# Ordering waits on the score buffers of the GAT edge passes, and gate increments ahead of the sync-queue transfers

A Trainium2 kernel in raw Bass, reviewed for correctness before it was run.

## The reference

~~~python
import numpy as np
import jax
import jax.numpy as jnp
def _softmax(x, axis=-1):
    return jax.nn.softmax(x, axis=axis)
def _gelu(x):
    return jax.nn.gelu(x, approximate=True)
def _silu(x):
    return jax.nn.silu(x)
def _sigmoid(x):
    return jax.nn.sigmoid(x)
def _layernorm(x, axis=-1, eps=1e-05):
    m = jnp.mean(x, axis=axis, keepdims=True)
    v = jnp.var(x, axis=axis, keepdims=True)
    return (x - m) / jnp.sqrt(v + eps)
def _scatter_add(tgt, idx, src, axis=0):
    return tgt.at[idx].add(src)
def _segment_sum(src, seg, n):
    return jax.ops.segment_sum(src, seg, n)
kernel_name = 'mk_gnn_preln_d2_gnn_r64_813fa7'
def setup_inputs(seed: int=0):
    np.random.seed(seed)
    _w = jnp.asarray
    def _rec_inputs():
        import jax
        import jax.numpy as jnp
        _gk = jax.random.key(seed)
        x = -0.0003713 + 1 * jax.random.normal(jax.random.fold_in(_gk, 1), (100000, 128), jnp.float32)
        src = jax.random.randint(jax.random.fold_in(_gk, 2), (50000,), 0, 100000, jnp.int32)
        dst = jax.random.randint(jax.random.fold_in(_gk, 3), (50000,), 0, 100000, jnp.int32)
        _o = jnp.argsort(dst, stable=True)
        src = src[_o]
        dst = dst[_o]
        edge_attr_16 = 0.000254156 + 0.999948 * jax.random.normal(jax.random.fold_in(_gk, 11), (50000, 16), jnp.float32)
        return (x, src, dst, edge_attr_16)
    x, src, dst, edge_attr_16 = _rec_inputs()
    def _L0_gnn_setup():
        import jax, jax.numpy as jnp
        import numpy as np
        NEG_SLOPE = 0.2
        EPS = 1e-16
        N_NODES = 100000
        N_EDGES = 25000
        CHANNELS = 128
        M_LAYERS = 3
        def _gat_conv(x, src, dst, W, a_src, a_dst, b, n_nodes):
            h = x @ W
            s = h @ a_src
            d = h @ a_dst
            e = s[src] + d[dst]
            e = jnp.where(e > 0, e, NEG_SLOPE * e)
            e_max = jax.ops.segment_max(e, dst, num_segments=n_nodes)
            e_max = jnp.where(jnp.isfinite(e_max), e_max, 0.0)
            w = jnp.exp(e - e_max[dst])
            denom = jax.ops.segment_sum(w, dst, num_segments=n_nodes)
            alpha = w / (denom[dst] + EPS)
            out = jax.ops.segment_sum(alpha[:, None] * h[src], dst, num_segments=n_nodes)
            return out + b
        key = jax.random.key(seed)
        k1, k2, k3, k4, k5 = jax.random.split(key, 5)
        x = jax.random.normal(k1, (N_NODES, CHANNELS), dtype=jnp.float32)
        edge_index = jax.random.randint(k2, (2, N_EDGES), 0, N_NODES, dtype=jnp.int64)
        Ws = jax.random.normal(k3, (M_LAYERS, CHANNELS, CHANNELS), dtype=jnp.float32) / np.sqrt(CHANNELS)
        att_src = jax.random.normal(k4, (M_LAYERS, CHANNELS), dtype=jnp.float32) / np.sqrt(CHANNELS)
        att_dst = jax.random.normal(k5, (M_LAYERS, CHANNELS), dtype=jnp.float32) / np.sqrt(CHANNELS)
        bias = jnp.zeros((M_LAYERS, CHANNELS), dtype=jnp.float32)
        return {'x': x, 'edge_index': edge_index, 'Ws': Ws, 'att_src': att_src, 'att_dst': att_dst, 'bias': bias}
    _L0_gnn_all = _L0_gnn_setup()
    _L0_gnn_in = {k: v for k, v in _L0_gnn_all.items() if k in ('Ws', 'att_src', 'att_dst', 'bias')}
    del _L0_gnn_all
    def _L1_gnn_setup():
        import jax, jax.numpy as jnp
        import numpy as np
        N, E, H, DE = (50000, 12500, 128, 16)
        BN_EPS = 1e-05
        def _bn_eval(h, g, b, rm, rv):
            return g * (h - rm) * jax.lax.rsqrt(rv + BN_EPS) + b
        def _gin_layer(x, ei, ea, p, concat):
            enc_w, enc_b, w1, b1, g, be, rm, rv, w2, b2 = p
            ee = ea @ enc_w + enc_b
            src = x[ei[1]]
            h = jnp.concatenate([src, ee], axis=1) if concat else src + ee
            agg = jax.ops.segment_sum(h, ei[0], num_segments=x.shape[0])
            h = agg @ w1 + b1
            h = jax.nn.relu(_bn_eval(h, g, be, rm, rv))
            return h @ w2 + b2
        key = jax.random.key(seed)
        ks = jax.random.split(key, 32)
        d = {'x': jax.random.normal(ks[0], (N, H), jnp.float32), 'edge_index': jax.random.randint(ks[1], (2, E), 0, N, jnp.int64 if jax.config.jax_enable_x64 else jnp.int32), 'edge_attr': jax.random.normal(ks[2], (E, DE), jnp.float32), 'self_loop_index': 0, 'self_loop_type': 1, 'enc_w0': jax.random.normal(ks[3], (DE, H), jnp.float32) * 0.1, 'enc_b0': jax.random.normal(ks[4], (H,), jnp.float32) * 0.1, 'w1_0': jax.random.normal(ks[5], (H, 2 * H), jnp.float32) * 0.05, 'b1_0': jax.random.normal(ks[6], (2 * H,), jnp.float32) * 0.05, 'g0': jax.random.normal(ks[7], (2 * H,), jnp.float32), 'be0': jax.random.normal(ks[8], (2 * H,), jnp.float32) * 0.1, 'rm0': jax.random.normal(ks[9], (2 * H,), jnp.float32) * 0.1, 'rv0': jax.random.uniform(ks[10], (2 * H,), jnp.float32, 0.5, 1.5), 'w2_0': jax.random.normal(ks[11], (2 * H, H), jnp.float32) * 0.05, 'b2_0': jax.random.normal(ks[12], (H,), jnp.float32) * 0.05, 'enc_w': jax.random.normal(ks[13], (2, DE, H), jnp.float32) * 0.1, 'enc_b': jax.random.normal(ks[14], (2, H), jnp.float32) * 0.1, 'w1': jax.random.normal(ks[15], (2, 2 * H, 2 * H), jnp.float32) * 0.05, 'b1': jax.random.normal(ks[16], (2, 2 * H), jnp.float32) * 0.05, 'g': jax.random.normal(ks[17], (2, 2 * H), jnp.float32), 'be': jax.random.normal(ks[18], (2, 2 * H), jnp.float32) * 0.1, 'rm': jax.random.normal(ks[19], (2, 2 * H), jnp.float32) * 0.1, 'rv': jax.random.uniform(ks[20], (2, 2 * H), jnp.float32, 0.5, 1.5), 'w2': jax.random.normal(ks[21], (2, 2 * H, H), jnp.float32) * 0.05, 'b2': jax.random.normal(ks[22], (2, H), jnp.float32) * 0.05}
        return d
    _L1_gnn_all = _L1_gnn_setup()
    _L1_gnn_in = {k: v for k, v in _L1_gnn_all.items() if k in ('enc_w0', 'enc_b0', 'w1_0', 'b1_0', 'g0', 'be0', 'rm0', 'rv0', 'w2_0', 'b2_0', 'enc_w', 'enc_b', 'w1', 'b1', 'g', 'be', 'rm', 'rv', 'w2', 'b2')}
    del _L1_gnn_all
    return {'x': x, 'src': src, 'dst': dst, 'edge_attr_16': edge_attr_16, 'L0_gnn_Ws': _L0_gnn_in['Ws'], 'L0_gnn_att_src': _L0_gnn_in['att_src'], 'L0_gnn_att_dst': _L0_gnn_in['att_dst'], 'L0_gnn_bias': _L0_gnn_in['bias'], 'L1_gnn_enc_w0': _L1_gnn_in['enc_w0'], 'L1_gnn_enc_b0': _L1_gnn_in['enc_b0'], 'L1_gnn_w1_0': _L1_gnn_in['w1_0'], 'L1_gnn_b1_0': _L1_gnn_in['b1_0'], 'L1_gnn_g0': _L1_gnn_in['g0'], 'L1_gnn_be0': _L1_gnn_in['be0'], 'L1_gnn_rm0': _L1_gnn_in['rm0'], 'L1_gnn_rv0': _L1_gnn_in['rv0'], 'L1_gnn_w2_0': _L1_gnn_in['w2_0'], 'L1_gnn_b2_0': _L1_gnn_in['b2_0'], 'L1_gnn_enc_w': _L1_gnn_in['enc_w'], 'L1_gnn_enc_b': _L1_gnn_in['enc_b'], 'L1_gnn_w1': _L1_gnn_in['w1'], 'L1_gnn_b1': _L1_gnn_in['b1'], 'L1_gnn_g': _L1_gnn_in['g'], 'L1_gnn_be': _L1_gnn_in['be'], 'L1_gnn_rm': _L1_gnn_in['rm'], 'L1_gnn_rv': _L1_gnn_in['rv'], 'L1_gnn_w2': _L1_gnn_in['w2'], 'L1_gnn_b2': _L1_gnn_in['b2']}
def reference(x, src, dst, edge_attr_16, L0_gnn_Ws, L0_gnn_att_src, L0_gnn_att_dst, L0_gnn_bias, L1_gnn_enc_w0, L1_gnn_enc_b0, L1_gnn_w1_0, L1_gnn_b1_0, L1_gnn_g0, L1_gnn_be0, L1_gnn_rm0, L1_gnn_rv0, L1_gnn_w2_0, L1_gnn_b2_0, L1_gnn_enc_w, L1_gnn_enc_b, L1_gnn_w1, L1_gnn_b1, L1_gnn_g, L1_gnn_be, L1_gnn_rm, L1_gnn_rv, L1_gnn_w2, L1_gnn_b2):
    import jax
    import jax.numpy as jnp
    def _L0_gnn_ref(x, edge_index, Ws, att_src, att_dst, bias):
        import jax, jax.numpy as jnp
        import numpy as np
        NEG_SLOPE = 0.2
        EPS = 1e-16
        N_NODES = 100000
        N_EDGES = 25000
        CHANNELS = 128
        M_LAYERS = 3
        def _gat_conv(x, src, dst, W, a_src, a_dst, b, n_nodes):
            h = x @ W
            s = h @ a_src
            d = h @ a_dst
            e = s[src] + d[dst]
            e = jnp.where(e > 0, e, NEG_SLOPE * e)
            e_max = jax.ops.segment_max(e, dst, num_segments=n_nodes)
            e_max = jnp.where(jnp.isfinite(e_max), e_max, 0.0)
            w = jnp.exp(e - e_max[dst])
            denom = jax.ops.segment_sum(w, dst, num_segments=n_nodes)
            alpha = w / (denom[dst] + EPS)
            out = jax.ops.segment_sum(alpha[:, None] * h[src], dst, num_segments=n_nodes)
            return out + b
        n = x.shape[0]
        loop = jnp.arange(n, dtype=edge_index.dtype)
        src = jnp.concatenate([edge_index[0], loop])
        dst = jnp.concatenate([edge_index[1], loop])
        for m in range(Ws.shape[0]):
            x = x + jax.nn.sigmoid(_gat_conv(x, src, dst, Ws[m], att_src[m], att_dst[m], bias[m], n))
        return x
    def _L1_gnn_ref(x, edge_index, edge_attr, self_loop_index, self_loop_type, enc_w0, enc_b0, w1_0, b1_0, g0, be0, rm0, rv0, w2_0, b2_0, enc_w, enc_b, w1, b1, g, be, rm, rv, w2, b2):
        import jax, jax.numpy as jnp
        import numpy as np
        N, E, H, DE = (50000, 12500, 128, 16)
        BN_EPS = 1e-05
        def _bn_eval(h, g, b, rm, rv):
            return g * (h - rm) * jax.lax.rsqrt(rv + BN_EPS) + b
        def _gin_layer(x, ei, ea, p, concat):
            enc_w, enc_b, w1, b1, g, be, rm, rv, w2, b2 = p
            ee = ea @ enc_w + enc_b
            src = x[ei[1]]
            h = jnp.concatenate([src, ee], axis=1) if concat else src + ee
            agg = jax.ops.segment_sum(h, ei[0], num_segments=x.shape[0])
            h = agg @ w1 + b1
            h = jax.nn.relu(_bn_eval(h, g, be, rm, rv))
            return h @ w2 + b2
        n = x.shape[0]
        loops = jnp.arange(n, dtype=edge_index.dtype)
        ei = jnp.concatenate([edge_index, jnp.stack([loops, loops])], axis=1)
        sl_attr = jnp.zeros((n, edge_attr.shape[1]), edge_attr.dtype)
        sl_attr = sl_attr.at[:, self_loop_index].set(jnp.asarray(self_loop_type, edge_attr.dtype))
        ea = jnp.concatenate([edge_attr, sl_attr], axis=0)
        p0 = (enc_w0, enc_b0, w1_0, b1_0, g0, be0, rm0, rv0, w2_0, b2_0)
        h = jax.nn.relu(_gin_layer(x, ei, ea, p0, concat=False))
        for i in range(2):
            pi = tuple((a[i] for a in (enc_w, enc_b, w1, b1, g, be, rm, rv, w2, b2)))
            h = _gin_layer(h, ei, ea, pi, concat=True)
            if i < 1:
                h = jax.nn.relu(h)
        return h
    edge_index = jnp.stack([src, dst])
    h = jnp.maximum(_layernorm(x, axis=-1), 0.0)
    x = x + _L0_gnn_ref(h, edge_index, L0_gnn_Ws, L0_gnn_att_src, L0_gnn_att_dst, L0_gnn_bias)
    h = jnp.maximum(_layernorm(x, axis=-1), 0.0)
    x = x + _L1_gnn_ref(h, edge_index, edge_attr_16, 0, 1, L1_gnn_enc_w0, L1_gnn_enc_b0, L1_gnn_w1_0, L1_gnn_b1_0, L1_gnn_g0, L1_gnn_be0, L1_gnn_rm0, L1_gnn_rv0, L1_gnn_w2_0, L1_gnn_b2_0, L1_gnn_enc_w, L1_gnn_enc_b, L1_gnn_w1, L1_gnn_b1, L1_gnn_g, L1_gnn_be, L1_gnn_rm, L1_gnn_rv, L1_gnn_w2, L1_gnn_b2)
    return x
_drawn_inputs = setup_inputs
def setup_inputs(seed=0):
    import zlib
    import numpy as np
    out = dict(_drawn_inputs(seed))
    spreads = {'L0_gnn_bias': (0.0, 0.536)}
    factors = {'L0_gnn_att_src': 16.738,
     'L0_gnn_att_dst': 200.0,
     'L1_gnn_enc_w0': 8.0,
     'L1_gnn_enc_b0': 8.0,
     'L1_gnn_w1_0': 5.524,
     'L1_gnn_b1_0': 44.921,
     'L1_gnn_g0': 5.715,
     'L1_gnn_be0': 43.669,
     'L1_gnn_rm0': 21.404,
     'L1_gnn_rv0': 8.0,
     'L1_gnn_w2_0': 5.063,
     'L1_gnn_b2_0': 200.0,
     'L1_gnn_enc_b': 9.778,
     'L1_gnn_b1': 13.559,
     'L1_gnn_rm': 9.057,
     'L1_gnn_rv': 7.385,
     'L1_gnn_b2': 2.9,
     'L1_gnn_enc_w': 4.408,
     'L1_gnn_be': 2.677}
    for name, (base, spread) in spreads.items():
        noise = np.random.default_rng([zlib.crc32(name.encode()), seed]).standard_normal(out[name].shape)
        drawn = base * np.exp(spread * noise) if base else spread * noise
        out[name] = jnp.asarray(drawn.astype(out[name].dtype))
    for name, factor in factors.items():
        out[name] = (out[name] * factor).astype(out[name].dtype)
    return out
~~~

## The kernel before

This version failed with a data race:

~~~text
RaceCondition: Single-core race (core 0)
WRITE(bDT) without proper synchronization with prior op READ(bDT) which is DVE instruction #4430, but this WRITE is only synchronized with DVE instructions through #4428.
Prior Instruction I-11247 : DVE TensorCopy wait:S[q_dt]>=1 out=[dt.float32@SC_set:[[1568, 128], [392, 3], [1, 8]]] in=[dt.float32@bDT_set:[[24, 128], [1, 24]]]  update:S[q_d]++1
Current Instruction I-11249 : DVE TENSOR_TENSOR_REDUCE wait:S[q_g1]>=256 out=[dt.float32@bTL_set:[[1024, 128], [1, 128]], dt.float32@bDT_set:[[24, 128], [1, 1]]] in=[dt.float32@bXs_set+1024:[[2048, 128], [1, 128]], dt.float32@VR_set:[[768, 128], [1, 128]], 0, 1] isa_opcode=174 verify=True op_name=TENSOR_TENSOR_REDUCE rd1_en=True subdim=0 shape=CustomDveShape.TTSS imm2=0.0 row=1 perf_max=0 stateful=False 
~~~

Parts that the change does not touch are left out, as marked.

~~~python
from contextlib import ExitStack
import concourse.bass as bass
from concourse import mybir
ALU = mybir.AluOpType
ACT = mybir.ActivationFunctionType
F32 = mybir.dt.float32
I32 = mybir.dt.int32
BF16 = mybir.dt.bfloat16
P = 128
J = 4
TN = P * J
U = 8
M = 3
BIG = 1e30
EPS_LN = 1e-5
EPS_BN = 1e-5
EPS_SM = 1e-16
SLOPE = 0.2
C = 128
H = 256
DE = 16
EA = DE + 1
A_PARTS = (0, 0, 0, 1, 1, 2)
W_PARTS = (0, 1, 2, 0, 1, 0)
KA = EA * len(A_PARTS)
NQ_BLOCKS = 4
def gnn_program(nc, x, src, dst, attr, Ws, a_src, a_dst, gat_b, enc_w0, enc_b0, w1_0, b1_0, g_0, be_0, rm_0,
                rv_0, w2_0, b2_0, enc_w, enc_b, w1, b1, g, be, rm, rv, w2, b2, out):
    N = x.shape[0]
    E = src.shape[0]
    NT = -(-N // TN)
    NT += -NT % 4
    LAST = N - TN
    R = -(-E // (P * U))
    R += 1 - R % 2
    ET = R * U
    ETP = ET + 2 * U
    SLF = NQ_BLOCKS * P
    NB_ = NQ_BLOCKS
    EB = ET // NB_
    NR = (NT + 1) * TN
    TRASH = NR - P
    SKIP = 2 * N
    assert EB * NB_ == ET and EB <= P and R >= 7 and NT >= 16
    KP = (R - 4) // 4
    def dram(name, shape, dt=F32):
        return nc.dram_tensor(name, shape, dt, kind="Internal").ap()
# ... lines 48 to 52 left out
    AW = [C + EA, C, C]
# ... lines 54 to 64 left out
    with ExitStack() as ctx:
        def sb(name, shape, dt=F32):
            return ctx.enter_context(nc.sbuf_tensor(name, shape, dt))
        def sem(name):
            return ctx.enter_context(nc.semaphore(name))
        def sems(name, n):
            return [sem(f"{name}{k}") for k in range(n)]
        ps = [ctx.enter_context(nc.psum_tensor(f"ps{k}", [P, 512], F32)) for k in range(8)]
# ... lines 73 to 81 left out
        W = sb("W", [P, M, C])
# ... lines 83 to 85 left out
        ENC = sb("ENC", [EA, M, C])
        ENCT = sb("ENCT", [P, M, EA])
        EP = sb("EP", [EA, M, H])
        EPP = sb("EPP", [EA, 3, M, H], BF16)
        EPS = sb("EPS", [KA, M, H], BF16)
        BN = sb("BN", [P, 5, M, 2])
        BNS = sb("BNS", [P, M, 2])
        BNT = sb("BNT", [P, M, 2])
        B2 = sb("B2", [P, M, C])
        GBC = sb("GBC", [P, M])
        GB = sb("GB", [P, M, C])
        AR = sb("AR", [P, 2, M, C])
        VC = sb("VC", [P, 2 * M])
        VR = sb("VR", [P, 2 * M, C])
# ... lines 100 to 102 left out
        SC = sb("SC", [P, 4, ET])
# ... lines 104 to 106 left out
        ENDS = sb("ENDS", [1, 3, EB])
        CARRY = sb("CARRY", [1, EB + 1])
        COL = sb("COL", [P, 2])
        IDX = sb("IDX", [P, 7, ETP], I32)
        NEED = sb("NEED", [1, R], I32)
# ... lines 112 to 116 left out
        s_v = sem("s_v")
        s_gate = sem("s_gate")
        s_need = sem("s_need")
        n_idx = [0]
# ... lines 121 to 142 left out
        NW = len(weight_loads)
# ... lines 144 to 164 left out
        NA = NT // 2
# ... lines 166 to 196 left out
        RS = [(R + 1) // 2, R // 2]
# ... lines 198 to 209 left out
        q_sp = sems("q_sp", 2)
        q_gi, q_dt, q_d, q_ind = [sem(n) for n in ["q_gi", "q_dt", "q_d", "q_ind"]]
        k_v, k_p = sem("k_v"), sem("k_p")
        y_v, y_p = sem("y_v"), sem("y_p")
        z_v, z_p, z_a = sem("z_v"), sem("z_p"), sem("z_a")
        YV, YP = 6, 6
        ZV, ZP, ZA = 15, 12, 2
# ... lines 217 to 219 left out
        l_st = sems("l_st", 2)
        (p_fe, p_fl, p_kt, p_A, p_dg, p_ag, p_ev, p_c, p_cw, p_ce, p_rw, p_z, p_sg, p_o, p_oi, p_dt, p_dc,
         p_y, p_bs, p_bs2, p_mv, p_ve, p_rs, p_nr, p_nn) = [sem(n) for n in [
             "p_fe", "p_fl", "p_kt", "p_A", "p_dg", "p_ag", "p_ev", "p_c", "p_cw", "p_ce", "p_rw", "p_z", "p_sg", "p_o",
             "p_oi", "p_dt", "p_dc", "p_y", "p_bs", "p_bs2", "p_mv", "p_ve", "p_rs", "p_nr", "p_nn"]]
        s_zero = sem("s_zero")
        s_eps = sem("s_eps")
# ... lines 227 to 292 left out
        def inside(i):
            return not isinstance(i, int) or 0 <= i < R
        def past(i):
            return not isinstance(i, int) or i >= 0
        def by_block(cl):
            return cl.rearrange("p (i b) -> p b i", b=NB_)
        @block.sync
        def _(sp):
# ... lines 301 to 332 left out
            def tile_of(t):
                if isinstance(t, int) and (t + 1) * TN > N:
                    return last_tile
                return lambda buf: node_tile(t, buf)
            def stores_before(s, p, k):
                if isinstance(p, int) and 2 * p + k >= N // TN:
                    for kk in range(2):
                        sp.wait_ge(s[kk], 16 * (p + 1 + (kk < k)))
# ... lines 341 to 345 left out
            def set_stores_before(s, p, q, k):
                if isinstance(p, int) and 2 * p + k >= N // TN:
                    for st in range(2):
                        for kk in range(2):
# ... lines 350 to 356 left out
            def a_pair(p, q, n, first, last):
                if not first and not last:
                    for k in range(2):
                        sp.wait_ge(a_y, 2 * (p - 1) + k + 1)
                        sp.wait_ge(a_xc[2 * (1 - q) + k], 16 * (n + q + 1))
                        sp.dma_start(aX[:, 2 * (1 - q) + k, :, :], tile_of(2 * p + 2 + k)(x)).then_inc(a_x[2 * (1 - q) + k], 16)
                for k in range(2):
                    sp.wait_ge(a_x[2 * q + k], 16 * (n + 1))
                    set_stores_before(a_xc, p, q, k)
                    sp.dma_start(tile_of(2 * p + k)(xh_d[:, 0:C]), aX[:, 2 * q + k, :, :]).then_inc(a_xc[2 * q + k], 16)
                for m, (o, s) in enumerate(((x1_d, a_s1), (x2_d, a_s2))):
                    for k in range(2):
                        stores_before(s, p, k)
                        sp.wait_ge(a_o, 4 * p + 2 * m + k + 1)
                        sp.dma_start(tile_of(2 * p + k)(o), aO[:, k, m, :, :]).then_inc(s[k], 16)
                    if m == 0 and not (isinstance(p, int) and p < 2):
                        yg_out(p - 2, q)
                if not last:
                    h0_out(p + 1)
            for t in range(4):
                sp.dma_start(aX[:, t, :, :], node_tile(t, x)).then_inc(a_x[t], 16)
            sp.wait_ge(s_setup, 1)
            for g, q in enumerate(W_PARTS):
                sp.dma_start(EPS[g * EA:(g + 1) * EA, :, :], EPP[:, q, :, :]).then_inc(s_eps, 16)
            h0_out(0)
            a_rounds(sp, a_pair, NA - 4)
            yg_out(NA - 2, 0)
            yg_out(NA - 1, 1)
            with sp.Fori(0, R) as i:
                sp.dma_start(ind_d[bass.ds(i, 1), :, :].rearrange("o u (g n) -> (o u g) n", g=2),
                             zeros[0:2 * U, 0:U * P // 2]).then_inc(q_ind, 16)
            sp.wait_ge(k_v, 6)
            sp.wait_ge(q_ind, 16 * R)
            with nc.allow_non_contiguous_dma(reason="rows of every second partition"):
                for u in range(U):
                    sp.dma_start(ind_d[:, u, u * P:(u + 1) * P],
                                 slF[u // NB_:EB:U // NB_, (u % NB_) * P:(u % NB_ + 1) * P]).then_inc(q_ind, 16)
            def zero_tile(m, b, t):
                sp.dma_start(agg_d[m][b][bass.ds(t * TN, TN), :].rearrange("(p j) c -> p (j c)", j=J),
                             zeros[:, 0:J * AW[m]]).then_inc(s_zero, 16)
            def by_round(buf, i):
                return buf[bass.ds(i * P, P), :].rearrange("p (u c) -> p u c", u=U)
            each = (NT + 1) // R
            for m in range(M):
                def p1_round(i, s, n, m=m):
                    sp.wait_ge(q_g[s], 16 * U * row_sets(m, s, n))
                    sp.dma_start(by_round(xs_d, i), bXs[:, s, :, :]).then_inc(q_sp[s], 16)
                    if m == 0:
                        sp.dma_start(by_round(xhc_d, i), bXd[:, s, :, :]).then_inc(q_sp[s], 16)
                    for b in range(2):
                        for t in range(each):
                            zero_tile(m, b, i * each + t)
                b_rounds(sp, p1_round)
                for b in range(2):
                    for t in range(each * R, NT + 1):
                        zero_tile(m, b, t)
                def load_rows_of(i, rr, m=m):
                    s = rr % 2
                    sp.dma_start(bXs[:, s, :, :], by_round(xs_d, i)).then_inc(l_in[s], 16)
                    own = [xhc_d, x1c_d, x2c_d][m]
                    rows = by_round(own, i)[:, :, C:2 * C] if m == 0 else by_round(own, i)
                    sp.dma_start(pXd[:, rr, :, :], rows).then_inc(l_in[s], 16)
                def p2_round(i, rr, h, m=m):
                    s, r = rr % 2, m * R + i
                    if inside(i + 1):
                        if past(i - 1):
                            sp.wait_ge(p_ag, 2 * r)
                        if past(i - 3):
                            sp.wait_ge(p_o, 2 * (r - 2))
                        load_rows_of(i + 1, (rr + 1) % 4)
                    if inside(i):
                        if past(i - 2):
                            sp.wait_ge(p_rw, 2 * (r - 1))
                        sp.dma_start(pIN[:, s, :], ind_d[bass.ds(i, 1), :, :].rearrange("o u n -> (o u) n")
                                     ).then_inc(l_ix[s], 16)
                        if m == M - 1:
                            if past(i - 2):
                                sp.wait_ge(p_y, i - 1)
                            sp.dma_start(pXR[:, s, :, :], by_round(xhc_d, i)[:, :, 0:C]).then_inc(l_xr[s], 16)
                    if inside(i - 1) and m < M - 1:
                        sp.wait_ge(p_o, 2 * r)
                        sp.dma_start(by_round([x1c_d, x2c_d][m], i - 1), bOs[1 - s][:, :, 0:C]).then_inc(l_st[1 - s], 16)
                sp.wait_ge(q_d, (m + 1) * R)
                for s in range(2):
                    sp.wait_ge(q_sp[s], 16 * row_sets(m, s, RS[s] - 1))
                    if m:
                        sp.wait_ge(l_st[s], 16 * m * RS[s])
                if m == 0:
                    sp.wait_ge(q_ind, 16 * (R + U))
                load_rows_of(0, 0)
                p_rounds(sp, p2_round)
            def attrs(r, t0):
                for u in range(U):
                    left = E - (t0 + u) * P
                    if left > 0:
                        k = min(P, left)
                        sp.dma_start(dG[0:k, u, C:C + DE], attr[(t0 + u) * P:(t0 + u) * P + k, :]).then_inc(d_at, 16)
                    else:
                        sp.sem_inc(d_at, 16)
            def attr_round(r):
                sp.dma_start(dG[:, :, C:C + DE],
                             attr[bass.ds(r * (U * P), U * P), :].rearrange("(u p) c -> p u c", p=P)
                             ).then_inc(d_at, 16 * U)
            sp.wait_ge(s_dclr, 1)
            attr_round(0)
            with sp.Fori(1, R - 1) as i:
                sp.wait_ge(d_acc, U * i)
                attr_round(i)
            sp.wait_ge(d_acc, U * (R - 1))
            sp.wait_ge(d_at, 16 * U * (R - 1))
            attrs(R - 1, (R - 1) * U)
            for m in range(M):
                n0 = m * NT
                into = [g1_d, g2_d, out][m]
                def load_rows(k, t, m=m):
                    pick = tile_of(t)
                    own = pick(yg_d)[:, :, C:2 * C] if m == 0 else pick([None, g1_d, g2_d][m])
                    sp.dma_start(eG[:, k, :, :], own).then_inc(e_in[k], 16)
                    for b in range(2):
                        sp.dma_start(eA[:, k, b, :, 0:AW[m]], pick(agg_d[m][b])).then_inc(e_in[k], 16)
                def load_ea(k, t):
                    sp.dma_start(eET[:, k, :], eaT_d[bass.ds(t, 1), :, :].rearrange("o r n -> (o r) n")
                                 ).then_inc(e_et[k], 16)
                def load_y(k, t):
                    sp.dma_start(eY[:, k, :, :], tile_of(t)(yg_d)[:, :, 0:C]).then_inc(e_yi[k], 16)
                def e_out(p, more, m=m, n0=n0, into=into):
                    for k in range(2):
                        if isinstance(p, int) and 2 * p + k >= N // TN:
                            for kk in range(2):
                                sp.wait_ge(e_st[kk], 16 * (m * NA + p + 1 + (kk < k)))
# ... lines 487 to 506 left out
                if m:
                    def message_load(i, s, n, m=m):
                        sp.wait_ge(f_st[s], 16 * ((m - 1) * RS[s] + n + 1))
                        if not isinstance(i, int) or i > 1:
                            sp.wait_ge(d_acc, U * (m * R + i - 1))
                        sp.dma_start(message_slot(s), message_rows(i)).then_inc(f_ld[s], 16)
# ... lines 513 to 536 left out
        def _(pool):
# ... lines 538 to 571 left out
            def a_rstd(n, k, w):
                pool.wait_ge(a_mv, n)
                pool.sem_inc(s_gate, 1)
                pool.tensor_scalar(aVE[:, k, w, :], aMV[:, k, w, :, 1], EPS_LN, None, ALU.add).then_inc(a_pv, 1)
                pool.wait_ge(a_pv, n)
# ... lines 577 to 596 left out
            for m in range(M):
                def p1_gather(i, s, n, m=m):
                    if not isinstance(i, int) or i > 1:
                        pool.wait_ge(q_d, m * R + i - 1)
                        pool.wait_ge(q_sp[s], 16 * row_sets(m, s, n - 1))
                    pool.wait_ge(q_gi, m * R + i + 1)
                    pool.sem_inc(s_gate, 1)
                    for u in range(U):
                        pool.indirect_dma_start(bXs[:, s, u, :], None, gat_src[m],
# ... lines 606 to 615 left out
                def p2_scatter(i, s, m=m):
                    wid = 2 * C if m == M - 1 else C
                    pool.wait_ge(p_oi, m * R + i + 1)
                    for u in range(U):
                        if m == M - 1:
                            pool.wait_ge(p_nn, U * i + u + 1)
                        elif u % 4 == 0:
                            pool.wait_ge(p_o, 2 * (m * R + i) + u // 4 + 1)
                        pool.sem_inc(s_gate, 1)
                        pool.indirect_dma_start(gat_out[m], bass.IndirectOffsetOnAxis(ap=bOI[:, s, u:u + 1], axis=0),
                                                bOs[s][:, u, 0:wid], None, bounds_check=n_last,
                                                oob_is_err=False).then_inc(b_sc[s], 16)
                def p2_round(i, rr, h, m=m):
# ... lines 629 to 633 left out
                    if inside(i - 1):
                        pool.wait_ge(p_mv, i)
                        pool.sem_inc(s_gate, 1)
                        pool.tensor_scalar(bRS[:, 0, :], bMV[:, :, 1], EPS_LN, None, ALU.add).then_inc(p_ve, 1)
                        pool.wait_ge(p_ve, i)
# ... lines 639 to 653 left out
            def d_gather(r, u):
                if not isinstance(r, int) or r > 0:
                    pool.wait_ge(d_acc, U * (r - 1) + u + 1)
                pool.wait_ge(d_gi, r + 1)
                pool.sem_inc(s_gate, 1)
                pool.indirect_dma_start(dG[:, u, 0:C], None, gin_in[0],
                                        bass.IndirectOffsetOnAxis(ap=dGI[:, u:u + 1], axis=0),
                                        bounds_check=lim2, oob_is_err=False).then_inc(d_g[u], 16)
            def d_add(r, u):
                pool.wait_ge(d_oi, r + 1)
                pool.wait_ge(d_o, U * r + u + 1)
                if not isinstance(r, int) or U * r + u >= 2:
                    pool.wait_ge(d_a[u % 2], 16 * ((U // 2) * r + u // 2))
                pool.sem_inc(s_gate, 1)
                add_rows(0, u, dOI[:, u:u + 1])
            LAG = 3
# ... lines 670 to 682 left out
            for m in range(1, M):
                f0 = [(m - 1) * RS[s] for s in range(2)]
                def messages_out(i, s, n, f0=f0):
                    pool.wait_ge(f_g[s], 16 * U * (f0[s] + n + 1))
                    pool.sem_inc(s_gate, 1)
                    pool.dma_start(message_rows(i), fX[:, s, :, 0:C]).then_inc(f_st[s], 16)
                def messages_in(i, s, n, m=m, f0=f0):
                    if not isinstance(i, int) or i > 1 or m > 1:
                        pool.wait_ge(f_st[s], 16 * (f0[s] + n))
                    pool.sem_inc(s_gate, 1)
                    pool.tensor_copy(fGI[:, s, :], IDX[:, 1, bass.ds(i * U, U)]).then_inc(f_gi, 1)
                    rows_of = pool.value_load(NEED[0:1, bass.ds(i, 1)], min_val=0, max_val=16 * NA)
                    for k in range(2):
                        pool.wait_ge(e_st[k], rows_of + 16 * ((m - 1) * NA + 2))
                    pool.wait_ge(f_gi, (m - 1) * R + i + 1)
                    pool.sem_inc(s_gate, 1)
                    for u in range(U):
                        pool.indirect_dma_start(fX[:, s, u, 0:C], None, gin_in[m],
                                                bass.IndirectOffsetOnAxis(ap=fGI[:, s, u:u + 1], axis=0),
                                                bounds_check=n_last, oob_is_err=False).then_inc(f_g[s], 16)
                    if not isinstance(i, int) or i > 0:
                        messages_out(i - 1, 1 - s, n - 1 + s)
                b_rounds(pool, messages_in)
                messages_out(R - 1, 0, R // 2)
                def f_add(i, s, n, m=m):
                    r = m * R + i
                    for b in range(2):
                        if m > 1 or not isinstance(i, int) or i > 1:
                            pool.wait_ge(d_a[b], 16 * (U // 2) * (r - 1))
                    pool.sem_inc(s_gate, 1)
                    pool.tensor_copy(fOI[:, s, :], IDX[:, 6, bass.ds(i * U, U)]).then_inc(f_oi, 1)
                    pool.wait_ge(f_oi, (m - 1) * R + i + 1)
                    for u in range(U):
                        pool.wait_ge(d_o, U * r + u + 1)
                        pool.wait_ge(d_a[u % 2], 16 * ((U // 2) * r + u // 2))
                        pool.sem_inc(s_gate, 1)
                        add_rows(m, u, fOI[:, s, u:u + 1])
                b_rounds(pool, f_add)
        @block.scalar
        def _(act):
# ... lines 723 to 743 left out
            def a_pair(p, q, n, first, last):
                c = 2 if first else 4 * p
                for m in range(M):
                    for k in range(2):
# ... lines 748 to 750 left out
                        if m:
                            act.wait_ge(a_bk, 2 * M * p + 2 * (m - 1) + k + 1)
                            act.wait_ge([a_s1, a_s2][m - 1][k], 16 * (p + 1))
                            act.copy(aO[:, k, m - 1, :, :], ps[4 + k][:, :].rearrange("p (j c) -> p j c", j=J)
                                     ).then_inc(a_o, 1)
                    if m < 2 and not (isinstance(p, int) and p < 2):
                        normed_y(q, 4 * p - 2, m)
                if not last:
# ... lines 759 to 796 left out
            for m in range(M):
                def d_round(r, m=m):
                    for u in range(U):
                        act.wait_ge(d_acc, U * r + u + 1)
                        if not isinstance(r, int) or r > 0:
                            act.wait_ge(d_a[u % 2], 16 * ((U // 2) * (r - 1) + u // 2 + 1))
                        act.copy(dO[:, u, 0:AW[m]], ps[2 + u % 4][:, 0:AW[m]]).then_inc(d_o, 1)
# ... lines 804 to 832 left out
        def _(pe):
# ... lines 834 to 901 left out
            UP, DOWN = list(range(NB_)), list(range(NB_))[::-1]
# ... lines 903 to 919 left out
            for m in range(M):
# ... lines 921 to 970 left out
                def p2_round(i, rr, h, m=m):
                    s, r = rr % 2, m * R + i
                    if inside(i - 1):
# ... lines 974 to 976 left out
                        pe.wait_ge(l_ix[1 - s], 16 * (m * RS[1 - s] + h + (rr % 2 - 1) // 2 + 1))
                        if past(i - 2):
                            pe.wait_ge(p_z, 2 * (r - 1))
                        for u in range(U):
# ... lines 981 to 998 left out
            for m in range(M):
# ... lines 1000 to 1004 left out
                def d_round(i):
                    keys_out(i)
                    for u in range(U):
# ... lines 1008 to 1010 left out
                        pe.wait_ge(d_s, U * i + u + 1)
                        if not isinstance(i, int) or U * i + u >= 4:
                            pe.wait_ge(d_o, U * i + u - 3)
                        pe.matmul(ps[2 + u % 4][:, 0:AW[0]], dS[:, u, :], dG[:, u, 0:AW[0]], start=True, stop=True
# ... lines 1015 to 1071 left out
        def _(v):
# ... lines 1073 to 1147 left out
            def a_stats(buf, w, q, c, loads=None):
# ... lines 1149 to 1153 left out
                v.wait_ge(a_bs, c + 1)
                v.sem_inc(s_gate, 1)
                for k in range(2):
                    aggr(k, w)
# ... lines 1158 to 1204 left out
                return step
            def scan(out, keep, add, first, op0, op1):
                return v.tensor_tensor_scan(out=out, data0=keep, data1=add, initial=first, op0=op0, op1=op1)
            def in_column_order(cl, bank):
                return v.tensor_copy(by_block(cl), ps[bank][:, 0:ET].rearrange("p (b i) -> p b i", b=NB_))
            v.wait_ge(s_setup, 1)
            v.wait_ge(a_sy[0], 16 * (NA // 2 + 1))
            for k in range(1, 4):
                v.wait_ge(a_sy[k], 16 * (NA // 2 + 1))
            v.sem_inc(k_v, 1)
            v.tensor_copy(slT, rowS[:, 0, :])
            link(v.tensor_copy(slU, rowS[:, 1, :]))
            link(v.tensor_tensor(not_first, slT, slU, ALU.is_equal))
            v.sem_inc(k_v, 1)
            link(scan(open_first, not_first, not_first, 1.0, ALU.min, ALU.min))
            v.sem_inc(k_v, 1)
            v.wait_ge(k_p, 1)
            v.tensor_scalar(not_last_r, ps[0][0:EB, :], -1.0, 1.0, ALU.mult, ALU.add)
            link(v.tensor_scalar(cut_last_r, ps[0][0:EB, :], -BIG, None, ALU.mult))
            v.wait_ge(k_p, 2)
            v.tensor_copy(ENDS[:, 0, :], ps[7][0:1, 0:EB])
            link(scan(open_last_r, not_last_r, not_last_r, 1.0, ALU.min, ALU.min))
            v.sem_inc(k_v, 1)
            link(scan(shut_last_r, cut_last_r, cut_last_r, 0.0, ALU.min, ALU.min))
            v.wait_ge(k_p, 3)
            link(v.tensor_copy(ENDS[:, 1, :], ps[7][0:1, 0:EB]))
            v.sem_inc(k_v, 1)
            for b in range(NB_):
                ins = v.tensor_scalar(slF[:, b * P:(b + 1) * P], slT[:, b * P:(b + 1) * P], slU[:, b * P:b * P + 1], None,
                                      ALU.is_equal)
            link(ins)
            v.sem_inc(k_v, 1)
            v.wait_ge(k_p, 4)
            link(v.tensor_copy(ENDS[:, 2, :], ps[7][0:1, 0:EB]))
            for m in range(M):
                vs, vd = VR[:, 2 * m, :], VR[:, 2 * m + 1, :]
                next_s, next_d = [VR[:, (2 * m + 2 + t) % (2 * M), :] for t in range(2)]
                pick = 1 if m == 0 else 0
                heads = 3 if m == 0 else 1
                def indices(i, s, m=m, pick=pick):
                    v.tensor_copy(bGI[:, s, :, :], IDX[:, pick:pick + 2, bass.ds(i * U, U)]).then_inc(q_gi, 1)
                def p1_round(i, s, n, m=m, vs=vs, vd=vd, indices=indices, heads=heads):
                    v.wait_ge(q_g[s], 16 * U * row_sets(m, s, n))
                    for u in range(U):
                        ins = v.tensor_tensor_reduce(bTL[:, u, :], bXs[:, s, u, :], vs, 1.0, 0.0, ALU.mult, ALU.add,
                                                     bDT[:, 0, u:u + 1])
                        if m == 0:
                            v.tensor_tensor_reduce(bNE[:, u, :], bXd[:, s, u, C:2 * C], vd, 1.0, 0.0, ALU.mult, ALU.add,
                                                   bDT[:, 1, u:u + 1])
                            ins = v.tensor_tensor_reduce(bSW[:, u, :], bXd[:, s, u, C:2 * C], vs, 1.0, 0.0, ALU.mult,
                                                         ALU.add, bDT[:, 2, u:u + 1])
                    ins.then_inc(q_dt, 1)
                    if not isinstance(i, int) or i + 2 < R:
                        indices(i + 2, s)
                    v.wait_ge(q_dt, m * R + i + 1)
                    v.tensor_copy(SC[:, 0:heads, bass.ds(i * U, U)], bDT[:, 0:heads, :]).then_inc(q_d, 1)
                for k in range(2):
                    indices(k, k)
                if m:
                    y0 = (m - 1) * YP
                    link(v.tensor_tensor(SC[:, 3, :], SC[:, 1, :], is_last[:, :], ALU.mult))
                    v.sem_inc(y_v, 1)
                    v.memset(CARRY[:, 0:1], 0.0)
                    v.wait_ge(y_p, y0 + 1)
                    link(scan(slT, not_last_r, ps[0][0:EB, :], 0.0, ALU.mult, ALU.add))
                    v.sem_inc(y_v, 1)
                    v.wait_ge(y_p, y0 + 2)
                    link(scan(CARRY[:, 1:EB + 1], ENDS[:, 1, :], ps[7][0:1, 0:EB], 0.0, ALU.mult, ALU.add))
                    v.sem_inc(y_v, 1)
                    v.wait_ge(y_p, y0 + 3)
                    link(v.tensor_copy(COL[0:EB, 0:1], ps[7][0:EB, P:P + 1]))
                    v.sem_inc(y_v, 1)
                    v.wait_ge(y_p, y0 + 4)
                    link(v.tensor_copy(COL[0:EB, 1:2], ps[7][0:EB, P + 4:P + 5]))
                    link(v.scalar_tensor_tensor(out=slU, in0=open_last_r, scalar=COL[0:EB, 1:2], in1=slT, op0=ALU.mult,
                                                op1=ALU.add))
                    v.sem_inc(y_v, 1)
                    v.wait_ge(y_p, y0 + 5)
                    link(in_column_order(SC[:, 3, :], 1))
                    v.sem_inc(y_v, 1)
                    v.wait_ge(y_p, y0 + 6)
                    link(v.tensor_copy(SC[:, 1, :], ps[2][:, 0:ET]))
                def self_scores():
                    link(v.tensor_tensor(self_score[:, :], SC[:, 2, :], SC[:, 1, :], ALU.add))
                    link(v.scalar_tensor_tensor(out=self_score[:, :], in0=self_score[:, :], scalar=SLOPE,
                                                in1=self_score[:, :], op0=ALU.mult, op1=ALU.max))
                    link(v.tensor_tensor(self_score[:, :], self_score[:, :], mask_last[:, :], ALU.add))
# ... lines 1292 to 1294 left out
                b_rounds(v, p1_round)
                v.wait_ge(q_d, (m + 1) * R)
                if m == 0:
                    self_scores()
# ... lines 1299 to 1349 left out
                                            op1=ALU.add))
                v.wait_ge(z_a, m * ZA + 2)
                link(v.scalar_tensor_tensor(out=slU, in0=slU, scalar=EPS_SM, in1=slS, op0=ALU.add, op1=ALU.add))
                link(v.reciprocal(slR, slU))
                v.sem_inc(z_v, 1)
                v.wait_ge(z_p, z0 + 11)
                in_column_order(keys[:, 2, :], 4)
                link(in_column_order(keys[:, 3, :], 5))
                v.wait_ge(z_p, z0 + 12)
                link(in_column_order(keys[:, 5, :], 6))
                def early_fields(i, s):
                    v.tensor_copy(pFE[:, s, :, :], keys[:, 1:4, bass.ds(i * U, U)]).then_inc(p_fe, 1)
                def p2_round(i, rr, h, m=m, next_s=next_s, next_d=next_d):
                    s, r = rr % 2, m * R + i
                    if inside(i - 1):
                        v.wait_ge(p_ev, 2 * r)
                        v.tensor_copy(pFL[:, :, :], keys[:, 4:6, bass.ds((i - 1) * U, U)]).then_inc(p_fl, 1)
                    if inside(i + 1):
                        early_fields(i + 1, 1 - s)
                    if inside(i - 1):
                        v.wait_ge(p_fl, r)
                        if m or past(i - 2):
                            v.wait_ge(p_c, r - 1)
                        v.tensor_copy(pC[:, 1 - s, 0:1], pC[:, s, U:U + 1])
                        scan(pC[:, 1 - s, 1:U + 1], pFL[:, 0, :], bA[:, P - 1:U * P:P], pC[:, s, U:U + 1], ALU.mult,
                             ALU.add).then_inc(p_c, 1)
                    if inside(i):
                        v.wait_ge(p_fe, r + 1)
                        for u in range(U):
                            if u % 4 == 0:
                                v.wait_ge(p_kt, 2 * r + u // 4 + 1)
                            v.tensor_scalar(bNE[:, u, :], ps[u // 4][:, (u % 4) * P:(u % 4 + 1) * P], pFE[:, s, 0, u:u + 1],
                                            pFE[:, s, 1, u:u + 1], ALU.is_equal, ALU.mult).then_inc(p_A, 1)
                    if inside(i - 1):
                        for u in range(U):
                            if u % 4 == 0:
                                v.wait_ge(p_rw, 2 * (r - 1) + u // 4 + 1)
                            ins = v.scalar_tensor_tensor(out=bTH[:, u, :], in0=ps[4 + u // 4][:, (u % 4) * P:(u % 4 + 1) * P],
                                                         scalar=pFL[:, 1, u:u + 1], in1=GB[:, m, :], op0=ALU.mult, op1=ALU.add)
                            if u % 4 == 3:
                                ins.then_inc(p_z, 1)
                    if inside(i - 2) and m < M - 1:
                        v.wait_ge(p_o, 2 * (r - 1))
                        for u in range(U):
                            v.tensor_tensor_reduce(bTL[:, u, :], bOs[s][:, u, 0:C], next_d, 1.0, 0.0, ALU.mult, ALU.add,
                                                   bDT[:, 0, u:u + 1])
                            ins = v.tensor_tensor_reduce(bTL[:, u, :], bOs[s][:, u, 0:C], next_s, 1.0, 0.0, ALU.mult, ALU.add,
                                                         bDT[:, 1, u:u + 1])
                        ins.then_inc(p_dt, 1)
                        v.wait_ge(p_dt, r - 1)
                        v.tensor_copy(SC[:, 1:3, bass.ds((i - 2) * U, U)], bDT[:, 0:2, :]).then_inc(p_dc, 1)
                    if inside(i - 1):
                        if m or past(i - 3):
                            v.wait_ge(b_sc[1 - s], 16 * U * (m * RS[1 - s] + h + (s - 1) // 2))
                            if m < M - 1:
                                v.wait_ge(l_st[1 - s], 16 * (m * RS[1 - s] + h + (s - 1) // 2))
                            v.sem_inc(s_gate, 1)
                        v.tensor_copy(bOI[:, 1 - s, :], IDX[:, 4, bass.ds((i - 1) * U, U)]).then_inc(p_oi, 1)
                        for g in range(2):
                            v.wait_ge(p_sg, 2 * (r - 1) + g + 1)
                            v.tensor_tensor(bOs[1 - s][:, 4 * g:4 * g + 4, 0:C], bTH[:, 4 * g:4 * g + 4, :],
                                            pXd[:, (rr - 1) % 4, 4 * g:4 * g + 4, :], ALU.add).then_inc(p_o, 1)
                        if m == M - 1:
                            v.wait_ge(p_o, 2 * r)
                            v.wait_ge(l_xr[1 - s], 16 * (h + (s - 1) // 2 + 1))
                            v.tensor_tensor(bOs[1 - s][:, :, 0:C], bOs[1 - s][:, :, 0:C], pXR[:, 1 - s, :, :], ALU.add
                                            ).then_inc(p_y, 1)
                            v.wait_ge(p_y, i)
                            for u in range(U):
                                ins = v.bn_stats(bBS[:, u, :], bOs[1 - s][:, u, 0:C])
                            ins.then_inc(p_bs, 1)
                            v.wait_ge(p_bs, i)
                            v.sem_inc(s_gate, 1)
                            for u in range(U):
                                ins = v.bn_aggr(bMV[:, u, :], bBS[:, u, :])
                            ins.then_inc(p_bs2, 1)
                            v.wait_ge(p_bs2, i)
                            v.tensor_scalar(bNG[:, :], bMV[:, :, 0], -1.0, None, ALU.mult).then_inc(p_mv, 1)
                early_fields(0, 0)
                p_rounds(v, p2_round)
                if m < M - 1:
                    v.wait_ge(p_dc, (m + 1) * R)
            for s in range(2):
                v.wait_ge(b_sc[s], 16 * U * M * RS[s])
            v.wait_ge(p_nn, U * R)
            v.memset(dG[:, :, C + DE:C + EA], 1.0)
            link(v.memset(dG[:, :, C:C + DE], 0.0))
            v.sem_inc(s_dclr, 1)
            for m in range(M):
                if m == 0:
                    v.tensor_copy(dGI[:, :], IDX[:, 3, 0:U]).then_inc(d_gi, 1)
                def d_round(i, m=m):
# ... lines 1442 to 1466 left out
                    if m == 0:
                        for u in range(U):
                            v.wait_ge(d_g[u], 16 * (r + 1))
                        v.sem_inc(s_gate, 1)
                        v.tensor_copy(dGI[:, :], IDX[:, 3, bass.ds(i * U + U, U)]).then_inc(d_gi, 1)
                        if not isinstance(r, int) or r > 0:
                            for b in range(2):
                                v.wait_ge(d_a[b], 16 * (U // 2) * r)
                        v.sem_inc(s_gate, 1)
                        v.tensor_copy(dOI[:, :], IDX[:, 6, bass.ds(i * U, U)]).then_inc(d_oi, 1)
                if m == 0:
# ... lines 1478 to 1481 left out
                def add_up(p, m=m, n0=n0):
# ... lines 1483 to 1486 left out
                    if m == 0:
                        v.wait_ge(e_a, 2 * p + 2)
                        if not isinstance(p, int):
                            v.wait_ge(e_tp, 2 * p)
                        step = steps(e_q, 7 * p, 7)
# ... lines 1492 to 1505 left out
                    for k in range(2):
                        v.wait_ge(e_a, n0 + 2 * p + k + 1)
                        if not isinstance(p, int):
                            v.wait_ge(e_tp, n0 + 2 * p + k - 1)
                        v.tensor_tensor(eS[:, k, :, :], eA[:, k, 0, :, 0:C], eG[:, k, :, :], ALU.add
# ... lines 1511 to 1528 left out
_INS = ["x", "src", "dst", "edge_attr_16", "L0_gnn_Ws", "L0_gnn_att_src", "L0_gnn_att_dst", "L0_gnn_bias",
# ... lines 1530 to 1532 left out
def kernel(**inputs):
# ... lines 1534 to 1539 left out
    for name in _INS:
        a = _np.ascontiguousarray(inputs[name])
        arrays[f"in_{name}_dram"] = a
        args.append(nc.dram_tensor(f"in_{name}_dram", a.shape, _mybir.dt.from_np(a.dtype), kind="ExternalInput").ap())
    shape = inputs["x"].shape
    args.append(nc.dram_tensor("out_0_dram", shape, _mybir.dt.float32, kind="ExternalOutput").ap())
# ... lines 1546 to 1549 left out
~~~

## The change

The kernel computes a three-layer GAT followed by a three-layer GIN with hand-placed semaphores, streaming edges in 49 rounds of 8×128 rows. This version orders each round's attention-score reductions into `bDT` behind the copy that moved the previous round's scores into `SC`, through `q_d` in the first pass and `p_dc` in the second. It also puts a `sem_inc(s_gate, 1)` between a wait and the sync-engine DMAs that follow it.

~~~diff
--- before.py
+++ after.py
@@ -399,8 +399,9 @@
             each = (NT + 1) // R
             for m in range(M):
                 def p1_round(i, s, n, m=m):
                     sp.wait_ge(q_g[s], 16 * U * row_sets(m, s, n))
+                    sp.sem_inc(s_gate, 1)
                     sp.dma_start(by_round(xs_d, i), bXs[:, s, :, :]).then_inc(q_sp[s], 16)
                     if m == 0:
                         sp.dma_start(by_round(xhc_d, i), bXd[:, s, :, :]).then_inc(q_sp[s], 16)
                     for b in range(2):
@@ -422,20 +423,24 @@
                         if past(i - 1):
                             sp.wait_ge(p_ag, 2 * r)
                         if past(i - 3):
                             sp.wait_ge(p_o, 2 * (r - 2))
+                        sp.sem_inc(s_gate, 1)
                         load_rows_of(i + 1, (rr + 1) % 4)
                     if inside(i):
                         if past(i - 2):
                             sp.wait_ge(p_rw, 2 * (r - 1))
+                        sp.sem_inc(s_gate, 1)
                         sp.dma_start(pIN[:, s, :], ind_d[bass.ds(i, 1), :, :].rearrange("o u n -> (o u) n")
                                      ).then_inc(l_ix[s], 16)
                         if m == M - 1:
                             if past(i - 2):
                                 sp.wait_ge(p_y, i - 1)
+                                sp.sem_inc(s_gate, 1)
                             sp.dma_start(pXR[:, s, :, :], by_round(xhc_d, i)[:, :, 0:C]).then_inc(l_xr[s], 16)
                     if inside(i - 1) and m < M - 1:
                         sp.wait_ge(p_o, 2 * r)
+                        sp.sem_inc(s_gate, 1)
                         sp.dma_start(by_round([x1c_d, x2c_d][m], i - 1), bOs[1 - s][:, :, 0:C]).then_inc(l_st[1 - s], 16)
                 sp.wait_ge(q_d, (m + 1) * R)
                 for s in range(2):
                     sp.wait_ge(q_sp[s], 16 * row_sets(m, s, RS[s] - 1))
@@ -1244,8 +1249,10 @@
                 def indices(i, s, m=m, pick=pick):
                     v.tensor_copy(bGI[:, s, :, :], IDX[:, pick:pick + 2, bass.ds(i * U, U)]).then_inc(q_gi, 1)
                 def p1_round(i, s, n, m=m, vs=vs, vd=vd, indices=indices, heads=heads):
                     v.wait_ge(q_g[s], 16 * U * row_sets(m, s, n))
+                    if m or not isinstance(i, int) or i > 0:
+                        v.wait_ge(q_d, m * R + i)
                     for u in range(U):
                         ins = v.tensor_tensor_reduce(bTL[:, u, :], bXs[:, s, u, :], vs, 1.0, 0.0, ALU.mult, ALU.add,
                                                      bDT[:, 0, u:u + 1])
                         if m == 0:
@@ -1389,8 +1396,10 @@
                             if u % 4 == 3:
                                 ins.then_inc(p_z, 1)
                     if inside(i - 2) and m < M - 1:
                         v.wait_ge(p_o, 2 * (r - 1))
+                        if m or past(i - 3):
+                            v.wait_ge(p_dc, r - 2)
                         for u in range(U):
                             v.tensor_tensor_reduce(bTL[:, u, :], bOs[s][:, u, 0:C], next_d, 1.0, 0.0, ALU.mult, ALU.add,
                                                    bDT[:, 0, u:u + 1])
                             ins = v.tensor_tensor_reduce(bTL[:, u, :], bOs[s][:, u, 0:C], next_s, 1.0, 0.0, ALU.mult, ALU.add,
~~~

## The check

The check is the build for the chip, then a run in the instruction-level simulator with its race detector on. The run must end, and the outputs must be finite and agree with the reference within bounds. The ways it can end:

A. it passes
B. a data race: two accesses to the same memory (SBUF, PSUM or DRAM) that nothing orders, a PSUM bank conflict among them
C. a semaphore race: a wait that different increments can meet, or an increment or clear that is not ordered with a wait and can change what the wait sees
D. deadlock or hang: instructions wait on each other for ever, whether the build finds the cycle, the simulator stops, or the run times out
E. NaN or inf turns up in an output or on the way
F. wrong values: finite, but they differ from the reference by more than the check allows
G. a read of memory that was never written or still holds another tile's data, or an access out of bounds
H. the build refuses the kernel: no space, an operand or instruction that the hardware rules do not allow, or a check of the builder such as low-precision accumulation
I. the chip stops the program with an error

## The review, before the run

Sizes: E=50000 and U=8 give R=49, ET=392, EB=98 and NT=196. The old run reached the second round of `p1_round` with m=0, so everything after that is unproven. The old message also shows how strict the detector is: it rejected a DVE write after a DVE read because no semaphore covered it. Program order on one engine is not accepted as ordering between such DVE accesses.

**The reported fault, `bDT` in pass 1.** The copy into `SC` increments `q_d` once per round. At round i, `v.wait_ge(q_d, m * R + i)` asks for exactly the rounds already copied. Round 0 of m=0 skips the wait, and round 0 of m=1 asks for 49, which is met. The wait is on DVE's own earlier instruction, so it cannot hang. Closed.

**`bDT` in pass 2.** At round i, i-2 items of this layer are done, so the count is m·R+i-2 = r-2, as written. The first item of m=0 is covered by `v.wait_ge(q_d, (m + 1) * R)`. Closed.

**`bTL`, `bNE`, `bSW` in pass 1.** For m=0 each u writes three different scratch buffers. A rewrite in the next round follows `v.wait_ge(q_dt, m * R + i + 1)`. Safe.

**`bTL` in pass 2.** The dot-product block runs, for each u, a `tensor_tensor_reduce(bTL[:, u, :], ..., next_d, ...)` and straight after it a `tensor_tensor_reduce(bTL[:, u, :], ..., next_s, ...)`. Both write the same 128 columns of `bTL`. Between them there is no wait and no increment; `p_dt` is incremented only by the last instruction of the block. The added `p_dc` wait stands before the whole block and cannot separate the two. The values are scratch, so the numbers would be right, but this is an unordered write after write on DVE. It first runs at i=2 of m=0. Pass 1 avoided it by using three buffers; here `bNE` is busy with the one-hot blocks.

**Other pass 2 reuse on DVE.** `v.wait_ge(p_fl, r)` waits on a copy issued in the same round, so it covers all DVE work of the round before. That orders the rewrite of `bTH` and the reads of `bOs` by the reductions. `pFL` is protected by the preceding round's `p_sg` waits. `bOI` and `bOs` against the scatters wait on `b_sc`, and on `l_st` for the first two layers. These look sound.

**`bXs`, `bXd`.** The gather of round i waits for `q_d` at i-1 and for `q_sp`. The store waits for `q_g`: the 256 in the message is 16·8·2, matching two row sets. The first two gathers of m>0 rest on `q_gi`, issued after DVE has seen the tensor engine's `p_rw`.

**`s_gate`.** No visible line waits on it. Two engines already incremented it in the version that got this far, so a third adds no ambiguous wait. The SP waits already preceded these DMAs, so the gates add no visible cycle.

**Layers over DRAM.** Gathers of layer m+1 read rows scattered by layer m. The visible DVE waits leave the last two scatters to Pool lines that are not shown. The `xs_d` rewrite follows through `q_g`.

**Shapes, memory and numerics.** No shape, dtype or allocation changes, so a build refusal is unlikely. `IDX` has ET+2U columns for look-ahead. The arithmetic is unchanged but was never run to the end.

Least trusted: the pair of reductions into `bTL[:, u, :]` in `p2_round`. If that somehow passes, the unrun softmax, scatter and GIN phases offer more places for the same class of fault.

A 12%, B 73%, C 2%, D 4%, E 1%, F 4%, G 2%, H 1%, I 1%.

Forecast: B.

## The result

The version failed with a data race.

~~~text
RaceCondition: Single-core race (core 0)
WRITE(bTL) without proper synchronization with prior op WRITE(bTL) which is DVE instruction #6912, but this WRITE is only synchronized with DVE instructions through #6895.
Prior Instruction I-11735 : DVE TENSOR_TENSOR_REDUCE wait:S[p_o]>=2 out=[dt.float32@bTL_set:[[1024, 128], [1, 128]], dt.float32@bDT_set:[[24, 128], [1, 1]]] in=[dt.float32@bO_set:[[2048, 128], [1, 128]], dt.float32@VR_set+384:[[768, 128], [1, 128]], 0, 1] isa_opcode=174 verify=True op_name=TENSOR_TENSOR_REDUCE rd1_en=True subdim=0 shape=CustomDveShape.TTSS imm2=0.0 row=1 perf_max=0 stateful=False 
Current Instruction I-11736 : DVE TENSOR_TENSOR_REDUCE out=[dt.float32@bTL_set:[[1024, 128], [1, 128]], dt.float32@bDT_set+8:[[24, 128], [1, 1]]] in=[dt.float32@bO_set:[[2048, 128], [1, 128]], dt.float32@VR_set+256:[[768, 128], [1, 128]], 0, 1] isa_opcode=174 verify=True op_name=TENSOR_TENSOR_REDUCE rd1_en=True subdim=0 shape=CustomDveShape.TTSS imm2=0.0 row=1 perf_max=0 stateful=False 
~~~

## The repair

A later version passed the same check. Against the failing version:

~~~diff
--- before.py
+++ after.py
@@ -1396,19 +1396,19 @@
                             if u % 4 == 3:
                                 ins.then_inc(p_z, 1)
                     if inside(i - 2) and m < M - 1:
                         v.wait_ge(p_o, 2 * (r - 1))
                         if m or past(i - 3):
                             v.wait_ge(p_dc, r - 2)
                         for u in range(U):
                             v.tensor_tensor_reduce(bTL[:, u, :], bOs[s][:, u, 0:C], next_d, 1.0, 0.0, ALU.mult, ALU.add,
                                                    bDT[:, 0, u:u + 1])
-                            ins = v.tensor_tensor_reduce(bTL[:, u, :], bOs[s][:, u, 0:C], next_s, 1.0, 0.0, ALU.mult, ALU.add,
+                            ins = v.tensor_tensor_reduce(dO[:, u, 0:C], bOs[s][:, u, 0:C], next_s, 1.0, 0.0, ALU.mult, ALU.add,
                                                          bDT[:, 1, u:u + 1])
                         ins.then_inc(p_dt, 1)
                         v.wait_ge(p_dt, r - 1)
                         v.tensor_copy(SC[:, 1:3, bass.ds((i - 2) * U, U)], bDT[:, 0:2, :]).then_inc(p_dc, 1)
                     if inside(i - 1):
                         if m or past(i - 3):
                             v.wait_ge(b_sc[1 - s], 16 * U * (m * RS[1 - s] + h + (s - 1) // 2))
                             if m < M - 1:
                                 v.wait_ge(l_st[1 - s], 16 * (m * RS[1 - s] + h + (s - 1) // 2))
~~~

## Why

**The fault.** In `p2_round` on the vector engine, the block under `if inside(i - 2) and m < M - 1:` issues two reductions for each u. The first is `v.tensor_tensor_reduce(bTL[:, u, :], bOs[s][:, u, 0:C], next_d, ...)`. The second is `ins = v.tensor_tensor_reduce(bTL[:, u, :], bOs[s][:, u, 0:C], next_s, ...)`. Their sums go to different places, `bDT[:, 0, u:u + 1]` and `bDT[:, 1, u:u + 1]`, but their elementwise outputs go to the same 128 columns of `bTL`. Neither a wait nor an increment stands between them. The only increment on a reduction, `ins.then_inc(p_dt, 1)`, sits on the last one of the block. Both lines already stood in the version before, whose run stopped before reaching them.

**The trip.** The prior instruction reads `VR_set+384`, which is row 3 of `VR`, and the current one reads `VR_set+256`, which is row 2. Those are `next_d` and `next_s` for m=0. The `bDT` outputs stand at offsets 0 and 8, so u=0 in both. The prior instruction waits `S[p_o]>=2`; with `2 * (r - 1)` that gives r=2, so i=2. This is the first trip in which the block runs, and its first pair is the one that fails. The `p_dc` wait from the change is not issued in this trip, because `past(i - 3)` is false for i=2. In later trips it stands ahead of the whole block and could not separate the pair either.

**The numbers.** Counting one number per vector call, round i=2 issues the `pFL` copy, the `pFE` copy, the `pC` copy, the scan, eight one-hots into `bNE`, eight writes of `bTH`, then this reduction. If the reduction is #6912, then #6895 is the scan. That fits a chain in which the scan raises `p_c`, the tensor engine uses it, and the `bTH` writes wait on `p_rw`. The tensor-engine lines of that chain are left out, so this is inference. The same counting fits the earlier message, where #4428 is the last reduction, covered by `q_dt`, and #4430 the copy into `SC`.

**The repair.** One line changes: the second reduction now writes `dO[:, u, 0:C]`. The two outputs no longer overlap, and different u use different columns, so no two reductions of a block write the same columns. A rewrite in the next round is behind `v.wait_ge(p_dt, r - 1)`, which waits on the block's last reduction. In the lines shown, `dO` is otherwise written by the scalar engine in `d_round`, behind `d_acc`, in a later phase. This removes the conflict rather than hiding it. The later version passed.

**What the rest did.** The `q_d` wait cures the race of the version before: the run got through the first pass of layer 0 and stopped at the reduction after #6912 instead of after #4430. The `p_dc` wait looks redundant. The `p_o` wait just above it is met by additions issued in the previous round after that round's copy into `SC`. The new `s_gate` increments on the sync engine play no part in this fault.

**Not settled.** No run separates the `p_dc` wait or the sync-engine gates from the rest, so whether the passing version needs them is open.

## On a chip

Probably no harm, so this is an objection of the checker: in the lines shown nothing reads the contents of `bTL`, and the two sums land in different columns of `bDT`, so the order of the two scratch writes would not reach a result. This rests on the code as printed; the Trainium skill, page "VectorE: DVE Perf Modes", reports stale reads for back-to-back dependent vector instructions without a semaphore, but gives no measurement of two writes to the same columns.

## The review in hindsight

The forecast was right and named the exact pair, layer and trip. The deciding step was to take from the old message that on DVE "Program order on one engine is not accepted as ordering", and then to apply that to writes as well as reads: "Both write the same 128 columns of `bTL`. Between them there is no wait and no increment". Comparing with pass 1, where three scratch buffers are used per u, confirmed why the same reductions had run there.

Two smaller points. The `p_dc` wait was checked for its count and its first item and called closed, without asking whether it was needed; the preceding `v.wait_ge(p_o, 2 * (r - 1))` already orders the copy into `SC`, since those `p_o` increments come after it in the previous round. The closing remark that the softmax, scatter and GIN phases "offer more places for the same class of fault" was conditional on this pair passing; no further fault of that class turned up, since the later version differs in one line and passed.

## What to carry to other kernels

When a race report shows that the detector does not accept program order on one engine, look through the code not yet reached for every pair of back-to-back instructions with overlapping outputs, scratch outputs included. For a reduction that also writes its elementwise product, check what orders that scratch output against the next writer of the same columns, in the next trip too. A wait ahead of a block orders the block against the earlier work that its count covers and does nothing for two conflicting writes inside it.
